# A change to a kernel

A Trainium2 kernel in raw Bass. Each change is traced through the code before it is run; then its result is given, and at the end why.

## The inputs

From the reference program:

~~~python
kernel_name = 'mk_flamingo_gated_d2_seqx_r8_1c8099'
~~~

The reference program's inputs, by name, type and shape:

~~~text
x: float32 [8, 128, 128]
ctx_1024: float32 [8, 128, 128]
mask_BxS2_bf0: bool [8, 128]
g_xattn: float32 [2]
g_ffn: float32 [2]
L0_xattn_Wq: float32 [128, 1024]
L0_xattn_Wk: float32 [128, 1024]
L0_xattn_Wv: float32 [128, 1024]
L0_xattn_Wo: float32 [1024, 128]
L0_xattn_bo: float32 [128]
L0_ffn_gate_w: float32 [12, 128]
L0_ffn_expert_bias: float32 [12]
L0_ffn_w1: float32 [8, 256, 128]
L0_ffn_w2: float32 [8, 128, 256]
L1_xattn_Wq: float32 [128, 128]
L1_xattn_bq: float32 [128]
L1_xattn_Wk: float32 [128, 128]
L1_xattn_bk: float32 [128]
L1_xattn_Wv: float32 [128, 128]
L1_xattn_bv: float32 [128]
L1_xattn_Wo: float32 [128, 128]
L1_xattn_bo: float32 [128]
L1_ffn_router_w: float32 [128, 8]
L1_ffn_router_b: float32 [8]
L1_ffn_routed_w1: float32 [8, 128, 64]
L1_ffn_routed_w3: float32 [8, 128, 64]
L1_ffn_routed_w2: float32 [8, 64, 128]
L1_ffn_shared_w1: float32 [2, 128, 64]
L1_ffn_shared_w3: float32 [2, 128, 64]
L1_ffn_shared_w2: float32 [2, 64, 128]
~~~

## The kernel

This version passes the check below. Parts that the changes do not touch are left out, as marked.

~~~python
import math
from contextlib import ExitStack
import numpy as np
import concourse.bass as bass
from concourse import mybir
F32 = mybir.dt.float32
F32R = mybir.dt.float32r
BF16 = mybir.dt.bfloat16
U8 = mybir.dt.uint8
ALU = mybir.AluOpType
ACT = mybir.ActivationFunctionType
X = mybir.AxisListType.X
P = 128
B = 8
T = B * P
HALF = T // 2
HB = B // 2
# ... lines 18 to 35 left out
def ring_order():
    uses = [("k", 0, 0), ("k", 0, 1), ("t", 0, 0), ("v", 0, 0), ("q", 0, 0), ("q", 0, 1), ("v", 0, 1)]
    for u in range(UNITS):
        s = u // 2 + 1
        if s < STEPS:
            uses += ([("k", s, 0), ("q", s, 0), ("k", s, 1)] if u % 2 == 0 else
                     [("q", s, 1), ("v", s, 0), ("v", s, 1)])
        uses += {4: [("t", 0, 1)], 12: [("t", 1, 0)], 13: [("l", 0, 0)], 14: [("k1", 0), ("k1", 1)],
                 15: [("v1", 0), ("v1", 1)]}.get(u, [])
        uses += {8: [("y0", 0, 0)], 9: [("y0", 0, 1)]}.get(u, [])
    for n in range(N0):
        uses += {0: [("y0", 1, 0)], 1: [("y0", 1, 1)], 4: [("t", 1, 1)], 5: [("l", 0, 1)], 10: [("t", 2, 0), ("q1", 0)],
                 13: [("a", 0, 0), ("a", 0, 1)], 14: [("a", 1, 0), ("a", 1, 1)], 15: [("m", 0)]}.get(n, [])
    uses += [("a", 2, 0), ("a", 2, 1), ("w", 0), ("t", 2, 1), ("m", 1), ("q1", 1), ("o", 0), ("m", 2)]
# ... lines 50 to 63 stand in the diff
SPARE = [("s", 0, 0), ("s", 0, 1), ("t", 0, 0)]
AREAS = [("s", 1, 0), ("s", 1, 1), ("t", 0, 1)]
for seq in range(1, B):
    AREAS += [("s", seq + 1, 0), ("s", seq + 1, 1)] if seq + 1 < B else []
    AREAS += [("t", seq, 0), ("t", seq, 1)]
AREA = {name: k for k, name in enumerate(AREAS)}
def build(nc, x, ctxT, mask, g_x, g_f, w0, wo0, bo0, gw0, gb0, f0w1, f0w2,
          wqk1, bqk1, wv1, bv1, wo1, bo1, gw1, gb1, f1w13, f1w2,
          ident, causal, k_rows, zeros, pairs, rev0, rev1, out):
    with ExitStack() as ctx:
        def sb(name, shape, dt=F32):
            return ctx.enter_context(nc.sbuf_tensor(name, shape, dt))
        def sem(name):
            return ctx.enter_context(nc.semaphore(name))
        x_sb = sb("x_sb", [P, B, P])
# ... lines 79 to 90 left out
        maskb = sb("maskb", [P, B, P], BF16)
        warm_sb = sb("warm_sb", [P, 512], BF16)
        row_of = sb("row_of", [P, 4, 32])
        tanh_g = sb("tanh_g", [P, 4])
# ... lines 95 to 97 left out
        xn = sb("xn", [P, B, P])
# ... lines 99 to 101 left out
        stats = sb("stats", [P, B, 6])
        mv = sb("mv", [P, B, 2])
        var_eps = sb("var_eps", [P, B])
        neg_half = sb("neg_half", [P, B])
        rstd = sb("rstd", [P, B])
# ... lines 107 to 117 left out
        v1pad = arena_f[:, 0:4 * T].rearrange("p (b i n) -> p b i n", b=B, i=4)
# ... lines 119 to 132 left out
        wo1_sb = sb("wo1_sb", [P, P])
# ... lines 134 to 141 left out
        oT1 = sb("oT1", [P, T])
# ... lines 143 to 145 left out
        gate0 = sb("gate0", [P, B, E0])
        gate1 = sb("gate1", [P, HB, 2, 32])
        wzero = sb("wzero", [P, B])
# ... lines 149 to 167 left out
        def seqs(h):
            return slice(HB * h, HB * (h + 1))
        def batch(b):
            return slice(P * b, P * (b + 1))
        def by_seq(ap):
            return ap.rearrange("p (b k) -> p b k", b=HB)
        def nth(n, h):
            return 2 * n + h + 1
        def area(*name):
            return MB if name in SPARE else SLOT[AREA[name] % 3]
        in_x = [sem("in_x0"), sem("in_x1")]
        in_ctx = [sem("in_ctx0"), sem("in_ctx1")]
        in_id, in_mask, in_misc, in_r0, in_f0, in_f0w2, in_wo, in_w1, in_wv1, in_r1, in_f1, in_f1w2 = (
            sem(n) for n in ("in_id", "in_mask", "in_misc", "in_r0", "in_f0", "in_f0w2", "in_wo", "in_w1", "in_wv1",
                             "in_r1", "in_f1", "in_f1w2"))
        in_rows = sem("in_rows")
        in_w0 = [sem("in_w0a"), sem("in_w0b")]
        consts, ctx_hi, ctx_lo, mask_done, tanh_done, bog_done, bqk_done = (
            sem(n) for n in ("consts", "ctx_hi", "ctx_lo", "mask_done", "tanh_done", "bog_done", "bqk_done"))
        w_first = sem("w_first")
        w_hi, w_lo, f0_his, f0_los, f1_his, f1_los, w1_his, w1_los = (
            sem(n) for n in ("w_hi", "w_lo", "f0_his", "f0_los", "f1_his", "f1_los", "w1_his", "w1_los"))
        full = [sem("full0"), sem("full1")]
        logit_in = sem("logit_in")
        q_ready, k_ready, v_ready = sem("q_ready"), sem("k_ready"), sem("v_ready")
        scores, masked, maxed, shifted, turned, expd, o_full, o_sum, o_done = (
            sem(n) for n in ("scores", "masked", "maxed", "shifted", "turned", "expd", "o_full", "o_sum", "o_done"))
        stat, rstds, normed_, hi_, lo_, flat_, biased, res = (
            sem(n) for n in ("stat", "rstd", "xn", "xhi", "xlo", "xflat", "biased", "res"))
        diff, ediff, gated = ([sem(f"{n}{i}") for i in range(2)] for n in ("diff", "ediff", "gated"))
        h_full, hid_done, y_full, added = (sem(n) for n in ("h_full", "hid_done", "y_full", "added"))
        k1_his, k1_los, v1_done, v1_clear, v1_pad, k_moved = (
            sem(n) for n in ("k1_his", "k1_los", "v1_done", "v1_clear", "v1_pad", "k_moved"))
        warm_set = sem("warm_set")
        row_made, row_sent = sem("row_made"), sem("row_sent")
        k_sent, q_sent = sem("k_sent"), sem("q_sent")
        q1_his, q1_los, placed = sem("q1_his"), sem("q1_los"), sem("placed")
        q_moved = [sem(f"q_moved{i}") for i in range(2)]
        slot_full = [sem(f"slot_full{i}") for i in range(3)]
        maxed1, shifted1, expd1, o_copied, o_sum1, o_done1 = (
            sem(n) for n in ("maxed1", "shifted1", "expd1", "o_copied", "o_sum1", "o_done1"))
# ... lines 209 to 214 stand in the diff
            c = order[name]
            c[1] += 1
            ins.then_inc(c[0], 1)
            eng.wait_ge(c[0], c[1])
        def ring(name):
            return MB[:, USE[name] % 2, :]
        def wait_full(eng, name):
            eng.wait_ge(full[USE[name] % 2], USE[name] // 2 + 1)
# ... lines 223 to 229 stand in the diff
                    "b": (up1, 2 * a + 2)}[kind]
        def area_read(kind, b, j):
            return (maxed1 if kind == "s" else expd1), 2 * b + j + 1
        def wait_area(eng, *name):
            if name in SPARE:
# ... lines 235 to 245 left out
        def _(sp):
# ... lines 247 to 249 left out
            sp.dma_start(x_sb[:, seqs(0), :], xt[:, seqs(0), :]).then_inc(in_x[0], 16)
# ... lines 251 to 254 left out
            sp.dma_start(x_sb[:, seqs(1), :], xt[:, seqs(1), :]).then_inc(in_x[1], 16)
# ... lines 256 to 277 left out
            sp.dma_start(wo1_sb[:], wo1).then_inc(in_wv1, 16)
# ... lines 279 to 314 left out
            for k in range(4):
                sp.wait_ge(fin, k + 1)
                sp.dma_start(ot[:, 2 * k:2 * k + 2, :], xn[:, 2 * k:2 * k + 2, :]).then_inc(stored, 16)
            sp.wait_ge(stored, 64)
        @block.gpsimd
        def _(pool):
# ... lines 321 to 323 left out
            def rstd_of(n, h):
                pool.wait_ge(stat, nth(n, h))
                if n == h == 0:
                    pool.wait_ge(consts, 1)
                link(pool, "pool", g.tensor_scalar(var_eps[:, seqs(h)], mv[:, seqs(h), 1], EPS, None, ALU.add))
                g.tensor_tensor(rstd[:, seqs(h)], var_eps[:, seqs(h)], neg_half[:, seqs(h)], ALU.pow
                                ).then_inc(rstds, 1)
# ... lines 331 to 340 left out
            def split_f1(piece):
                sl = slice(320 * piece, 320 * (piece + 1))
                pool.wait_ge(f1_his, piece + 1)
                g.tensor_tensor(f1_lo[:, sl], ew_raw[:, sl], f1_hi[:, sl].bitcast(F32), ALU.subtract
                                ).then_inc(f1_los, 1)
            def add_bias(n, h):
                pool.wait_ge(normed_, HB * nth(n, h))
                pool.wait_ge(bog_done, 2)
                g.tensor_tensor(x_sb[:, seqs(h), :], x_sb[:, seqs(h), :],
                                bog[:, n // 2].unsqueeze(1).to_broadcast([P, HB, P]), ALU.add).then_inc(biased, 1)
            def shift(u, b):
# ... lines 352 to 357 stand in the diff
            def best_difference(n, h):
                pool.wait_ge(diff[n], h + 1)
                g.tensor_tensor(rs[:, 3, :], euler[:], rs[:, 2, :], ALU.pow).then_inc(ediff[n], 1)
            g.memset(warm_sb[:], 0.0).then_inc(warm_set, 1)
            const(neg_half[:], -0.5)
            g.memset(gate1[:], 0.0).then_inc(gate_clear, 1)
            g.memset(k1_lo.bitcast(F32), 0.0).then_inc(row_made, 1)
            rstd_of(0, 0)
# ... lines 366 to 373 left out
            hooks = {0: [lambda: split_w0(2, 0), lambda: split_w0(2, 1)],
                     2: [lambda: rstd_of(0, 1), lambda: split_w0(3, 0), lambda: split_w0(3, 1)],
                     3: [lambda: add_bias(0, 0)], 5: [lambda: add_bias(0, 1)],
                     6: [lambda: split_f0(0)], 7: [lambda: split_f0(1)], 8: [lambda: split_f0(2)],
                     9: [lambda: split_f0(3)], 10: [lambda: rstd_of(1, 0)], 14: [lambda: best_difference(0, 0)]}
            for u in range(UNITS):
                shift(u, 0)
                shift(u, 1)
                for hook in hooks.get(u, ()):
                    hook()
            rstd_of(1, 1)
            best_difference(0, 1)
            rstd_of(2, 0)
# ... lines 387 to 396 stand in the diff
            best_difference(1, 0)
            rstd_of(3, 1)
            best_difference(1, 1)
        @block.scalar
        def _(act):
            sc = nc.scalar
            def split_ctx(h):
                act.wait_ge(in_ctx[h], 16)
                sc.activation(ctxT_hi[:, half(h)], ctx_f[:, half(h)], ACT.Copy).then_inc(ctx_hi, 1)
            def split_w0(gr, part):
                sl = slice(0, 512) if part == 0 else slice(512, 768)
                act.wait_ge(in_w0[gr % 2], 16 * (gr // 2 + 1))
                sc.activation(w0_hi[:, gr, sl], w0_raw[:, gr % 2, sl], ACT.Copy).then_inc(w_hi, 1)
            def split_f0(piece):
                sl = slice(512 * piece, 512 * (piece + 1))
                act.wait_ge(in_f0, 16)
                sc.activation(f0_hi[:, sl], ew_raw[:, sl], ACT.Copy).then_inc(f0_his, 1)
            def split_f1(piece):
                sl = slice(320 * piece, 320 * (piece + 1))
                act.wait_ge(in_f1, 16)
                if piece == 0:
                    act.wait_ge(k_sent, 48)
                sc.activation(f1_hi[:, sl], ew_raw[:, sl], ACT.Copy).then_inc(f1_his, 1)
            def split_w1(j):
                sl = slice(P * j, P * (j + 1))
                act.wait_ge(in_w1, 32)
                sc.activation(w1_hi[:, sl], w1_raw[:, sl], ACT.Copy, scale=SCALE1 if j == 0 else 1.0
                              ).then_inc(w1_his, 1)
            def xnT_hi_copy(n, h):
                name = ("t", n, h)
                wait_full(act, name)
                sc.activation(xnT_hi[:, half(h)], ring(name), ACT.Copy).then_inc(hi_, 1)
            def queries0(s, p):
# ... lines 430 to 433 left out
                ins = sc.activation(qT[:, s % 2, p, :], ring(name), ACT.Copy, scale=SCALE0)
                ins.then_inc(q_ready, 1)
            def keys0(s, p):
# ... lines 437 to 440 left out
                ins = sc.activation(kT[:, s % 2, p, :], ring(name), ACT.Copy)
                ins.then_inc(k_ready, 1)
            def values0(s, w):
# ... lines 444 to 447 left out
                ins = sc.activation(v0[:, s % 2, 2 * w:2 * w + 2, :], ring(name).rearrange("p (b n) -> p b n", b=2),
                                    ACT.Copy)
                ins.then_inc(v_ready, 1)
            def exp0(u, b):
# ... lines 452 to 454 left out
                sc.activation(PT[:, b], TP[:, b, :].rearrange("p (h q) -> p h q", h=H4), ACT.Exp).then_inc(expd, 1)
            def keys1(h):
# ... lines 457 to 460 left out
                sc.activation(k1_hi[:, half(h)], ring(name), ACT.Identity, bias=bqk[:, 1:2]).then_inc(k1_his, 1)
            def key_rows():
                act.wait_ge(in_rows, 16)
                act.wait_ge(row_made, 1)
                sc.activation(k1_hi, k1_lo.bitcast(F32), ACT.Identity, bias=k_rows_sb[:, 0:1]).then_inc(row_made, 1)
            def queries1(h):
# ... lines 467 to 470 left out
                sc.activation(q1_hi[:], ring(name), ACT.Identity, bias=bqk[:, 0:1]).then_inc(q1_his, 1)
            def values1(h, i):
# ... lines 473 to 475 left out
                sc.activation(v1pad[:, :, i].rearrange("p b (j d) -> p b j d", j=4)[:, *heads],
                              v1f[:].rearrange("p b (j d) -> p b j d", j=4)[:, *heads], ACT.Copy).then_inc(v1_pad, 1)
            def silu0(n, c):
# ... lines 479 to 482 left out
                sc.activation(hid[:, n % 2, c, :], bank[:, c, :], ACT.Silu).then_inc(hid_done, 1)
            def place_queries(i):
                name = ("p", i)
                wait_full(act, name)
                sc.activation(q1s[:, i, half(1)], ring(name), ACT.Copy).then_inc(placed, 1)
            def exp1(b, j):
                wait_area(act, "t", b, j)
                if b > 2:
                    wait_full(act, ("o", b - 3))
                elif b == j == 0:
                    act.wait_ge(full[USE["y0", 1, 1] % 2], USE["y0", 1, 1] // 2 + 1)
# ... lines 494 to 499 stand in the diff
                if b > 1:
                    act.wait_ge(o_done1, b - 1)
                sc.activation(o_sb[:, b % 2], ring(name)[:, 0:2 * P], ACT.Copy).then_inc(o_copied, 1)
            def silu_1(n):
# ... lines 504 to 507 left out
                sc.activation(hid[:, n % 2, 0, :], bank[:, 0, :], ACT.Silu).then_inc(silu1, 1)
            def gates_hi(h):
# ... lines 510 to 515 left out
                sc.activation(gateT[0:64, :], ring(name)[0:64, :], ACT.Copy).then_inc(gate_hi, 1)
            def select_rows():
                act.wait_ge(in_pairs, 16)
                sc.activation(sel, sel_raw, ACT.Copy).then_inc(pairs_done, 1)
# ... lines 520 to 534 left out
            sc.activation(tanh_g[:], gates_in[:], ACT.Tanh).then_inc(tanh_done, 1)
            hooks = {0: [lambda: split_w0(2, 0), lambda: split_w0(2, 1)], 2: [lambda: split_w0(3, 0), lambda: split_w0(3, 1)],
# ... lines 537 to 540 left out
            for u in range(UNITS):
# ... lines 542 to 553 left out
                for hook in hooks.get(u, ()):
                    hook()
# ... lines 556 to 558 left out
            hooks = {4: [lambda: xnT_hi_copy(1, 1)],
                     6: [lambda: values1(0, 0), lambda: values1(0, 1)], 7: [lambda: values1(0, 2), lambda: values1(0, 3)],
                     8: [lambda: values1(1, 0), lambda: values1(1, 1)], 9: [lambda: values1(1, 2), lambda: values1(1, 3)], 10: [lambda: xnT_hi_copy(2, 0)], 11: [lambda: queries1(0)], 12: [select_rows]}
            for n in range(N0):
                silu0(n, 0)
                silu0(n, 1)
                for hook in hooks.get(n, ()):
                    hook()
            exp1(0, 0)
            exp1(0, 1)
            xnT_hi_copy(2, 1)
            queries1(1)
            copy_outputs(0)
            exp1(1, 0)
# ... lines 573 to 587 stand in the diff
            hooks = {1: [lambda: gates_hi(0)], 2: [lambda: xnT_hi_copy(3, 1)], 5: [lambda: gates_hi(1)]}
            for n in range(N1):
                silu_1(n)
                for hook in hooks.get(n, ()):
                    hook()
        @block.vector
        def _(dve):
            v = nc.vector
            def statistics(n, h):
                if n == 0:
                    dve.wait_ge(in_x[h], 16)
                for b in range(HB * h, HB * (h + 1)):
                    ins = v.bn_stats(stats[:, b, :], x_sb[:, b, :])
# ... lines 601 to 604 left out
            def normed(n, h):
                dve.wait_ge(rstds, nth(n, h))
                dve.wait_ge(stat, nth(n, h))
                for b in range(HB * h, HB * (h + 1)):
                    v.scalar_tensor_tensor(xn[:, b, :], x_sb[:, b, :], mv[:, b, 0:1], rstd[:, b:b + 1].to_broadcast([P, P]),
                                           ALU.subtract, ALU.mult).then_inc(normed_, 1)
            def xnT_lo_copy(n, h):
                name = ("t", n, h)
                dve.wait_ge(hi_, nth(n, h))
                if n % 2:
                    v.tensor_copy(xnT[:], ring(name)).then_inc(flat_, 1)
                ins = v.tensor_tensor(xnT_lo[:, half(h)], ring(name), xnT_hi[:, half(h)].bitcast(F32), ALU.subtract)
                ins.then_inc(lo_, 1)
# ... lines 618 to 626 left out
            def make_mask(h):
                dve.wait_ge(in_mask, 32)
                v.scalar_tensor_tensor(maskb[:, seqs(h), :], by_seq(mask_u8[:, half(h)]), MASKED,
                                       causal_sb[:].unsqueeze(1).to_broadcast([P, HB, P]), ALU.mult, ALU.min
                                       ).then_inc(mask_done, 1)
            def output_bias():
                dve.wait_ge(tanh_done, 1)
                for n in range(2):
                    v.tensor_scalar(bog[:, n], bo_sb[:, n], tanh_g[:, n:n + 1], None, ALU.mult).then_inc(bog_done, 1)
            def add_mask(u, b):
# ... lines 637 to 641 left out
                v.tensor_tensor(S_sb[:, b].rearrange("p (r a) k -> p r a k", r=2),
                                SP[:, :, 2 * P * b:2 * P * (b + 1)].rearrange("p r (a k) -> p r a k", a=2),
                                maskb[:, HB * h + 2 * w + b, :].unsqueeze(1).unsqueeze(1).to_broadcast([P, 2, 2, P]), ALU.add
# ... lines 645 to 650 left out
            def normalise(u):
# ... lines 652 to 659 left out
                v.transpose(R[:].rearrange("p (m r) -> p m r", r=32),
                            rsumT[:].rearrange("p b c -> p (b c)").unsqueeze(2).to_broadcast([P, 8, 32])).then_inc(o_sum, 1)
                dve.wait_ge(o_sum, 3 * u + 3)
                if u >= 8:
                    wait_full(dve, ("y0", 0, w))
# ... lines 665 to 680 stand in the diff
                t_ = lambda k: rt[:, k, :, 0:ne]
                wide = lambda ap: ap.unsqueeze(2).to_broadcast([P, HB, ne])
                over = lambda r: r[:].unsqueeze(1).to_broadcast([P, HB, ne])
                L = logit[:, :, 0:ne]
                def first_best(src, best, onehot):
                    link(dve, "dve", v.tensor_reduce(rs[:, best, :], src, X, ALU.max))
                    link(dve, "dve", v.tensor_tensor(t_(2), src, wide(rs[:, best, :]), ALU.is_equal))
                    link(dve, "dve", v.tensor_tensor(t_(2), t_(2), over(rev_sb[n]), ALU.mult))
                    link(dve, "dve", v.tensor_reduce(rs[:, 7, :], t_(2), X, ALU.max))
                    link(dve, "dve", v.tensor_tensor(t_(onehot), t_(2), wide(rs[:, 7, :]), ALU.is_equal))
                if 0 in parts:
                    name = ("l", n, h)
                    wait_full(dve, name)
                    if h == 0:
                        dve.wait_ge((in_r0, in_r1)[n], 48)
                    v.tensor_tensor(L, ring(name)[:, 0:HB * ne].rearrange("p (b e) -> p b e", e=ne), over(gb_sb[n]), ALU.add
                                    ).then_inc(logit_in, 1)
                    dve.wait_ge(logit_in, nth(n, h))
                    first_best(L, 0, 0)
                if 1 in parts:
                    link(dve, "dve", v.scalar_tensor_tensor(t_(3), t_(0), -3.0e38, L, ALU.mult, ALU.add))
                    first_best(t_(3), 1, 1)
                    v.tensor_tensor(rs[:, 2, :], rs[:, 1, :], rs[:, 0, :], ALU.subtract).then_inc(diff[n], 1)
            def route_gates(n, h):
                ne = E0 if n == 0 else E1
                t_ = lambda k: rt[:, k, :, 0:ne]
                wide = lambda ap: ap.unsqueeze(2).to_broadcast([P, HB, ne])
                dve.wait_ge(ediff[n], h + 1)
                link(dve, "dve", v.tensor_scalar(rs[:, 4, :], rs[:, 3, :], 1.0, None, ALU.add))
                link(dve, "dve", v.reciprocal(rs[:, 5, :], rs[:, 4, :]))
                if n == 0:
                    link(dve, "dve", v.tensor_scalar(rs[:, 5, :], rs[:, 5, :], tanh_g[:, 2:3], None, ALU.mult))
                link(dve, "dve", v.tensor_tensor(rs[:, 6, :], rs[:, 5, :], rs[:, 3, :], ALU.mult))
                v.tensor_tensor(t_(4), t_(0), wide(rs[:, 5, :]), ALU.mult)
                link(dve, "dve", v.tensor_tensor(t_(5), t_(1), wide(rs[:, 6, :]), ALU.mult))
                if n == 1 and h == 1:
                    wait_full(dve, ("g", 0))
                if n == 0:
                    v.tensor_tensor(gate0[:, seqs(h), :], t_(4), t_(5), ALU.add).then_inc(gated[n], 1)
                else:
                    if h == 0:
                        dve.wait_ge(gate_clear, 1)
                    twice = [t_(k).unsqueeze(2).to_broadcast([P, HB, 2, ne]) for k in (4, 5)]
                    v.tensor_tensor(gate1[:, :, :, 0:ne], *twice, ALU.add).then_inc(gated[n], 1)
                if n == 0:
                    dve.wait_ge(gated[0], h + 1)
                    link(dve, "dve", v.tensor_reduce(wzero[:, seqs(h)], gate0[:, seqs(h), E0F:E0], X, ALU.add))
                    for b in range(HB * h, HB * (h + 1)):
                        ins = v.scalar_tensor_tensor(x_sb[:, b, :], xn[:, b, :], wzero[:, b:b + 1], x_sb[:, b, :],
                                                     ALU.mult, ALU.add)
                    link(dve, "dve", ins)
            def expert0(n):
# ... lines 733 to 736 left out
                for t in range(HB):
                    b = HB * h + t
                    ins = v.scalar_tensor_tensor(x_sb[:, b, :], OC[:, n % 2, batch(t)], gate0[:, b, e:e + 1], x_sb[:, b, :],
                                                 ALU.mult, ALU.add)
# ... lines 741 to 748 left out
            def split_w1(j):
                sl = slice(P * j, P * (j + 1))
                dve.wait_ge(w1_his, j + 1)
                v.scalar_tensor_tensor(w1_lo[:, sl], w1_raw[:, sl], SCALE1 if j == 0 else 1.0, w1_hi[:, sl].bitcast(F32),
                                       ALU.mult, ALU.subtract).then_inc(w1_los, 1)
# ... lines 754 to 765 left out
            def values1(h):
# ... lines 767 to 769 left out
                ins = v.tensor_tensor(v1f[:, seqs(h), :], by_seq(ring(name)),
                                      bv1_sb[:].unsqueeze(1).to_broadcast([P, HB, P]), ALU.add)
                ins.then_inc(v1_done, 1)
            def max1(b, j):
                wait_area(dve, "s", b, j)
                ins = v.tensor_reduce(NM[:].rearrange("p (j r) -> p j r", r=32)[:, 2 * j:2 * j + 2, 24:28],
                                      area("s", b, j)[:].rearrange("p j (i k) -> p j i k", i=4), X, ALU.max, negate=True)
                ins.then_inc(maxed1, 1)
            def shift1(b):
# ... lines 779 to 781 left out
                v.tensor_tensor(q1s[:, :, batch(b)], q1s[:, :, batch(b)].bitcast(F32),
                                ring(name)[:, 0:P].unsqueeze(1).to_broadcast([P, 4, P]), ALU.add).then_inc(shifted1, 1)
            def normalise1(b):
                dve.wait_ge(o_copied, b + 1)
                v.transpose(sumT[:], o_sb[:, b % 2, P:2 * P].rearrange("p (c r) -> p c r", r=32)).then_inc(o_sum1, 1)
                dve.wait_ge(o_sum1, 3 * b + 1)
                v.reciprocal(rsum1[:], sumT[:, :, 0:4]).then_inc(o_sum1, 1)
                dve.wait_ge(o_sum1, 3 * b + 2)
                if b > 1:
                    dve.wait_ge(o_done1, b - 1)
                v.transpose(R1[:, b % 2].rearrange("p (c i d) -> p c i d", c=4, i=4),
                            rsum1[:].unsqueeze(3).to_broadcast([P, 4, 4, DH1])).then_inc(o_sum1, 1)
                if b == B - 1:
                    dve.wait_ge(o_sum1, 3 * (b + 1))
                    dve.wait_ge(o_done1, b)
                    v.tensor_tensor(oT1[:, batch(b)], o_sb[:, b % 2, 0:P], R1[:, b % 2], ALU.mult).then_inc(o_done1, 1)
            def hidden1(n):
# ... lines 799 to 803 left out
                ins = v.tensor_tensor(hid[:, n % 2, 1, :], hid[:, n % 2, 0, :], bank[:, 1, :], ALU.mult)
                if c == C1 - 1:
                    ins.then_inc(up1, 2)
                else:
# ... lines 808 to 810 left out
                    v.tensor_tensor(hid[:, n % 2, 1, :], hid[:, n % 2, 1, :], ring(("b", n)), ALU.mult).then_inc(up1, 1)
            def gates_lo(h):
                dve.wait_ge(gate_hi, h + 1)
                v.tensor_tensor(gateT[32:64, :], ring(("g", h))[32:64, :], gateT[32:64, :].bitcast(F32), ALU.subtract
                                ).then_inc(gate_lo, 1)
            def finish(h, w):
                b = HB * h + 2 * w
                dve.wait_ge(y1_full, C1 * (h + 1))
                v.scalar_tensor_tensor(xn[:, b:b + 2, :], TP[:, h, 2 * P * w:2 * P * (w + 1)].rearrange("p (b d) -> p b d", b=2),
                                       tanh_g[:, 3:4], x_sb[:, b:b + 2, :], ALU.mult, ALU.add).then_inc(fin, 1)
# ... lines 821 to 823 left out
            normed(0, 0)
            split_w0(1)
            xnT_lo_copy(0, 0)
            make_mask(0)
            hooks = {1: [lambda: split_ctx(1)], 2: [lambda: statistics(0, 1), output_bias], 3: [lambda: normed(0, 1)],
                     4: [lambda: xnT_lo_copy(0, 1)], 5: [lambda: make_mask(1)],
                     10: [lambda: stats_after(1, 0), bias_qk],
                     11: [lambda: split_w1(0), lambda: split_w1(1), lambda: normed(1, 0)],
                     12: [lambda: xnT_lo_copy(1, 0)], 13: [lambda: route_best(0, 0, (0,))],
                     14: [lambda: route_best(0, 0, (1,)), lambda: keys1(0), lambda: keys1(1)],
# ... lines 834 to 840 stand in the diff
                tile_max(u, 1)
                if u:
                    normalise(u - 1)
# ... lines 844 to 850 stand in the diff
                     9: [lambda: xnT_lo_copy(2, 0), lambda: queries1(0)], 12: [lambda: max1(0, 0)],
                     13: [lambda: max1(0, 1)], 14: [lambda: shift1(0)]}
            dve.wait_ge(consts, 6)
            for n in range(N0):
                expert0(n)
                for hook in hooks.get(n, ()):
                    hook()
            stats_of_sum(1)
            max1(1, 0)
            normed(2, 1)
            max1(1, 1)
            xnT_lo_copy(2, 1)
            shift1(1)
# ... lines 864 to 891 stand in the diff
                    hook()
            finish(1, 0)
            finish(1, 1)
        @block.tensor
        def _(pe):
            mm = nc.tensor.matmul
# ... lines 898 to 907 left out
            def three(out_, w, m, start=True, stop=True):
                mm(out_, w[0], m[0], start=True, stop=False)
                mm(out_, w[0], m[1], start=False, stop=False)
                return mm(out_, w[1], m[0], start=False, stop=True)
            def keep_clock(dst, times):
                for _ in range(times):
                    ins = mm(dst, warm_sb[:, 0:P], warm_sb[:, 0:dst.shape[-1]], start=True, stop=True)
                return ins
            def fill_wait(b):
                name = ("w", b)
                done(name, keep_clock(take(name)[:, 0:256], 12))
            def xn_transposes(n, h):
                name = ("t", n, h)
                bank = take(name)
                pe.wait_ge(normed_, HB * nth(n, h))
                if n == h == 0:
                    pe.wait_ge(in_id, 16)
                for b in range(HB):
                    ins = nc.tensor.transpose(bank[:, batch(b)], xn[:, HB * h + b, :], id_sb[:])
                done(name, ins)
# ... lines 928 to 941 left out
            def queries0(s, p):
# ... lines 943 to 945 left out
                if g == 0:
                    pe.wait_ge(lo_, nth(0, h))
                c = slice(P * p, P * (p + 1))
                done(name, three(bank, (w0_hi[:, g, c], w0_lo[:, g, c]), (xnT_hi[:, half(h)], xnT_lo[:, half(h)])))
            def values0(s, w):
# ... lines 951 to 954 left out
                for b in range(2):
                    o = batch(HB * h + 2 * w + b)
# ... lines 957 to 1008 left out
            def logits(n, h):
# ... lines 1010 to 1012 left out
                pe.wait_ge(flat_, nth(n, h))
# ... lines 1014 to 1017 left out
            def hidden0(n):
                h, e = n // E0F, n % E0F
                if n == 0:
                    pe.wait_ge(f0_los, 4)
                    pe.wait_ge(masked, 2 * UNITS)
                    pe.wait_ge(lo_, nth(1, 0))
# ... lines 1024 to 1027 left out
                if n == E0F:
                    pe.wait_ge(lo_, nth(1, 1))
# ... lines 1030 to 1058 left out
            def queries1(h):
                name = ("q1", h)
                bank = take(name)
                pe.wait_ge(lo_, nth(2, h))
                done(name, three(bank, (w1_hi[:, 0:P], w1_lo[:, 0:P]), (xnT_hi[:, half(h)], xnT_lo[:, half(h)])))
            def spread_queries(i):
# ... lines 1065 to 1069 left out
                mm(bank, head_sel[rows, 0], q1_hi[rows, :], start=True, stop=False)
                done(name, mm(bank, head_sel[rows, 1], q1_lo[rows, :], start=False, stop=True))
# ... lines 1072 to 1088 left out
            def scores1(b, j):
                name = ("s", b, j)
                bank = area_for(*name)
                pe.wait_ge(k_moved, 16)
                wait_queries(pe, b)
                last = [None, None]
                for i in range(4):
                    for r in range(2):
                        rows = slice(32 * (2 * j + r), 32 * (2 * j + r + 1))
                        last[r] = mm(bank[:, r, batch(i)], q1s[rows, i, batch(b)], k1s[rows, i, batch(b)],
                                     start=True, stop=True)
                area_done(name, last)
            def turned1(b, j):
                name = ("t", b, j)
                bank = area_for(*name)
                pe.wait_ge(shifted1, b + 1)
                last = [None, None]
                for i in range(4):
                    for r in range(2):
                        rows = slice(32 * (2 * j + r), 32 * (2 * j + r + 1))
                        last[r] = mm(bank[:, r, batch(i)], k1s[rows, i, batch(b)], q1s[rows, i, batch(b)],
                                     start=True, stop=True)
                area_done(name, last)
# ... lines 1112 to 1116 left out
            def values_of(b):
# ... lines 1118 to 1120 left out
                for i in range(4):
                    for j in range(4):
                        rows = slice(32 * j, 32 * (j + 1))
                        mm(bank[rows, 0:P], v1pad[:, b, i, rows], PT1[b % 3][:, j, i, :], start=(i == 0), stop=(i == 3))
            def sums_of(b):
                name = ("o", b)
                for i in range(4):
                    for j in range(4):
                        rows = slice(32 * j, 32 * (j + 1))
                        ins = mm(ring(name)[rows, P:2 * P], row_of[:, i, :], PT1[b % 3][:, j, i, :],
                                 start=(i == 0), stop=(i == 3))
                done(name, ins)
# ... lines 1133 to 1144 stand in the diff
                if n == 0:
                    pe.wait_ge(f1_los, 4)
                    pe.wait_ge(lo_, nth(3, 0))
                    pe.wait_ge(*area_read("t", B - 2, 1))
                elif n == 1:
                    pe.wait_ge(*area_read("t", B - 1, 0))
                elif n > 1:
                    pe.wait_ge(up1, 2 * (n - 1))
                    if n == C1:
                        pe.wait_ge(lo_, nth(3, 1))
# ... lines 1155 to 1158 left out
            def expert1(n):
# ... lines 1160 to 1162 left out
                if n == 0:
                    pe.wait_ge(in_f1w2, 16)
                    pe.wait_ge(*area_read("t", B - 1, 1))
                for t in range(HB):
                    ins = mm(TP[:, h, batch(t)], hid[:, n % 2, 1, batch(t)], f1_w2[:, c, :],
                             start=(first and t == 0), stop=last, skip_group_check=True)
                ins.then_inc(y1_full, 1)
# ... lines 1170 to 1177 stand in the diff
                done(name, ins)
            def spread_gates(n):
                name = ("b", n)
                bank = take(name)
                pe.wait_ge(pairs_done, 1)
                pe.wait_ge(gate_lo, n // C1 + 1)
                c = pair1(n)
                done(name, mm(bank, pair_sel[:, c, :], gateT[:], start=True, stop=True))
            pe.wait_ge(warm_set, 1)
            keep_clock(SP[:, 0, :], 20)
            keys0(0, 0)
            keys0(0, 1)
            xn_transposes(0, 0)
# ... lines 1191 to 1194 left out
            hooks = {4: [lambda: xn_transposes(0, 1)], 12: [lambda: xn_transposes(1, 0)], 13: [lambda: logits(0, 0)],
                     14: [lambda: keys1(0), lambda: keys1(1)], 15: [lambda: values1(0), lambda: values1(1)]}
            pe.wait_ge(consts, 8)
            for u in range(UNITS + 1):
# ... lines 1199 to 1215 left out
                for hook in hooks.get(u, ()):
                    hook()
# ... lines 1218 to 1225 left out
            hooks = {0: [lambda: output0(1, 0)], 1: [lambda: output0(1, 1)], 4: [lambda: xn_transposes(1, 1)],
                     5: [lambda: logits(0, 1)], 10: [lambda: xn_transposes(2, 0)], 14: [lambda: scores1(0, 1)],
                     15: [lambda: maxima1(0), lambda: scores1(1, 0)]}
            mid = {10: [lambda: queries1(0)], 13: [lambda: scores1(0, 0)]}
            for n in range(N0):
                for hook in hooks.get(n, ()):
                    hook()
                if n + 1 < N0:
                    hidden0(n + 1)
# ... lines 1235 to 1241 stand in the diff
            fill_wait(0)
            xn_transposes(2, 1)
            maxima1(1)
            scores1(2, 0)
            scores1(2, 1)
            queries1(1)
            outputs1(0)
            turned1(1, 0)
            turned1(1, 1)
            maxima1(2)
            scores1(3, 0)
            scores1(3, 1)
            spread_queries(0)
            spread_queries(1)
            turned1(2, 0)
            spread_queries(2)
            turned1(2, 1)
            spread_queries(3)
            for b in range(3, B):
# ... lines 1261 to 1275 stand in the diff
            outputs1(B - 2)
            xn_transposes(3, 0)
# ... lines 1278 to 1296 stand in the diff
                if n == 4:
                    gates_turn(1)
                expert1(n)
def kernel(**inp):
    import numpy as np
# ... lines 1302 to 1339 left out
    out = nc.dram_tensor("out_x", (B, P, P), F32, kind="ExternalOutput").ap()
# ... lines 1341 to 1343 left out
~~~

## The check

Each version is built for the chip and then run in the instruction-level simulator with its race detector on. The run must end, and the outputs must be finite and agree with the reference within bounds. A version can fail by a data race, a semaphore race, a deadlock, NaN or inf, wrong values, a read of memory that it has not written, or a refusal by the build. The simulator fills memory that was never written with NaN and refuses most reads of bytes that still belong to an earlier tile. The race detector takes semaphore waits and drains, with what follows from them, as order. Queue order serves between TensorE's matmuls and transposes, except in the row-tile case below; on another engine it does not order a compute instruction's write after an earlier compute instruction's read, whatever the distance. It also counts as data races, when nothing orders them, two engines on one PSUM bank and 32-partition quadrant, reads included; two matmuls from different row tiles of one tiling mode into one bank and quadrant; and two Pool instructions in which different Q7 cores both read or both write the same 16 partitions, the cores being counted from each operand's start partition. A wait on an engine's compute instruction covers its earlier compute instructions. Most reads of SBUF or PSUM bytes last written under another tensor's name are refused, padding included.

## Change 1, to the kernel above

~~~diff
--- before.py
+++ after.py
@@ -50,14 +50,14 @@
     uses += [("p", i) for i in range(4)]
     for b in range(3, B):
         uses.append(("m", b))
-        uses += {7: [("y1", 0, 0), ("y1", 0, 1)]}.get(b, [])
+        uses += {6: [("y1", 0)]}.get(b, [])
         uses.append(("o", b - 2))
     uses += [("o", B - 2), ("t", 3, 0), ("o", B - 1), ("l", 1, 0)]
-    uses += [("y1", 1, 0), ("y1", 1, 1), ("g", 0), ("b", 1), ("t", 3, 1)]
+    uses += [("y1", 1), ("g", 0), ("b", 1)]
     for n in range(2, N1):
         if pair1(n) < C1 - 1:
             uses.append(("b", n))
-        uses += {2: [("l", 1, 1)], 4: [("g", 1)]}.get(n, [])
+        uses += {2: [("t", 3, 1)], 3: [("l", 1, 1)], 4: [("g", 1)]}.get(n, [])
     return uses
 RING = ring_order()
 USE = {name: k for k, name in enumerate(RING)}
@@ -209,6 +209,7 @@
         gate_clear = sem("gate_clear")
         gate_hi, gate_lo, pairs_done, in_pairs = sem("gate_hi"), sem("gate_lo"), sem("pairs_done"), sem("in_pairs")
         h1_full, silu1, up1, y1_full = (sem(n) for n in ("h1_full", "silu1", "up1", "y1_full"))
+        scaled = sem("scaled")
         fin, stored = sem("fin"), sem("stored")
         order = {e: [sem(f"{e}_order"), 0] for e in ("dve", "pool")}
         def link(eng, name, ins):
@@ -223,7 +224,7 @@
         def ring_read(kind, a, b=0):
             return {"k": (k_ready, 2 * a + b + 1), "q": (q_ready, 2 * a + b + 1), "v": (v_ready, 2 * a + b + 1),
                     "t": (lo_, nth(a, b)), "l": (logit_in, nth(a, b)),
-                    "y0": (res, 2 * a + b + 1), "y1": (res, 4 + 2 * a + b + 1),
+                    "y0": (res, 2 * a + b + 1), "y1": (res, 6) if a else (scaled, 1),
                     "k1": (k1_los, a + 1), "v1": (v1_done, a + 1), "q1": (q1_los, a + 1),
                     "m": (shifted1, a + 1), "o": (o_copied, a + 1), "g": (gate_lo, a + 1),
                     "p": (placed, a + 1), "a": ((maxed1, 1), (maxed1, 2), (expd1, 1))[a if kind == "a" else 0],
@@ -352,6 +353,9 @@
                 pool.wait_ge(maxed, 2 * u + b + 1)
                 g.tensor_tensor(S_sb[:, b], S_sb[:, b], nmax[:, b].unsqueeze(2).to_broadcast([P, H4, P]), ALU.add
                                 ).then_inc(shifted, 1)
+            def residual1():
+                pool.wait_ge(scaled, 1)
+                g.tensor_tensor(x_sb[:, seqs(0), :], x_sb[:, seqs(0), :], xn[:, seqs(0), :], ALU.add).then_inc(res, 1)
             def normalise1(b):
                 pool.wait_ge(o_sum1, 3 * (b + 1))
                 g.tensor_tensor(oT1[:, batch(b)], o_sb[:, b % 2, 0:P], R1[:, b % 2], ALU.mult).then_inc(o_done1, 1)
@@ -387,10 +391,13 @@
             add_bias(2, 0)
             rstd_of(2, 1)
             hooks = {0: [lambda: add_bias(2, 1)], 2: [lambda: split_f1(0), lambda: split_f1(1)],
-                     3: [lambda: split_f1(2), lambda: split_f1(3)], 7: [lambda: rstd_of(3, 0)]}
+                     3: [lambda: split_f1(2), lambda: split_f1(3)]}
             for b in range(B):
                 for hook in hooks.get(b, ()):
                     hook()
+                if b == B - 2:
+                    residual1()
+                    rstd_of(3, 0)
                 if b > 1:
                     normalise1(b - 2)
             normalise1(B - 2)
@@ -494,6 +501,10 @@
                 ins = sc.activation(PT1[b % 3][:, 2 * j:2 * j + 2], area("t", b, j)[:].rearrange("p j (i q) -> p j i q", i=4),
                                     ACT.Exp)
                 ins.then_inc(expd1, 1)
+            def scale_output():
+                name = ("y1", 0)
+                wait_full(act, name)
+                sc.activation(xn[:, seqs(0), :], by_seq(ring(name)), ACT.Copy, scale=tanh_g[:, 1:2]).then_inc(scaled, 1)
             def copy_outputs(b):
                 name = ("o", b)
                 wait_full(act, name)
@@ -573,15 +584,15 @@
             exp1(1, 1)
             for i in range(4):
                 place_queries(i)
-            hooks = {2: [lambda: split_f1(0), lambda: split_f1(1)], 3: [lambda: split_f1(2), lambda: split_f1(3)]}
+            hooks = {2: [lambda: split_f1(0), lambda: split_f1(1)], 3: [lambda: split_f1(2), lambda: split_f1(3)],
+                     6: [scale_output]}
             for b in range(2, B):
                 for hook in hooks.get(b, ()):
                     hook()
-                if 2 < b < B - 1:
+                if b > 2:
                     copy_outputs(b - 2)
                 exp1(b, 0)
                 exp1(b, 1)
-            copy_outputs(B - 3)
             copy_outputs(B - 2)
             xnT_hi_copy(3, 0)
             copy_outputs(B - 1)
@@ -665,16 +676,22 @@
                 v.tensor_tensor(oT[:, 2 * g:2 * g + 2, 2 * P * w:2 * P * (w + 1)],
                                 OC[:, 0, :].rearrange("p (a q) -> p a q", a=2),
                                 R[:].unsqueeze(1).to_broadcast([P, 2, 2 * P]), ALU.mult).then_inc(o_done, 1)
-            def residual(n, h, w):
-                name = ("y0" if n == 0 else "y1", h, w)
+            def residual(h, w):
+                name = ("y0", h, w)
                 b = HB * h + 2 * w
                 wait_full(dve, name)
-                dve.wait_ge(biased, nth(n, h))
+                dve.wait_ge(biased, nth(0, h))
                 ins = v.scalar_tensor_tensor(x_sb[:, b:b + 2, :], ring(name)[:, 0:2 * P].rearrange("p (b d) -> p b d", b=2),
-                                             tanh_g[:, n:n + 1], x_sb[:, b:b + 2, :], ALU.mult, ALU.add)
+                                             tanh_g[:, 0:1], x_sb[:, b:b + 2, :], ALU.mult, ALU.add)
                 ins.then_inc(res, 1)
+            def residual1():
+                name = ("y1", 1)
+                wait_full(dve, name)
+                dve.wait_ge(biased, nth(1, 1))
+                v.scalar_tensor_tensor(x_sb[:, seqs(1), :], by_seq(ring(name)), tanh_g[:, 1:2], x_sb[:, seqs(1), :],
+                                       ALU.mult, ALU.add).then_inc(res, 1)
             def stats_after(n, h):
-                dve.wait_ge(res, 2 * nth(n // 2, h))
+                dve.wait_ge(res, 2 * (h + 1) if n == 1 else 5 + h)
                 statistics(n, h)
             def route_best(n, h, parts=(0, 1)):
                 ne = E0 if n == 0 else E1
@@ -834,7 +851,7 @@
                      15: [lambda: values1(0), lambda: values1(1), lambda: route_gates(0, 0)]}
             for u in range(UNITS):
                 if u in (9, 10):
-                    residual(0, 0, u - 9)
+                    residual(0, u - 9)
                 add_mask(u, 0)
                 tile_max(u, 0)
                 add_mask(u, 1)
@@ -844,7 +861,7 @@
                 for hook in hooks.get(u, ()):
                     hook()
             normalise(UNITS - 1)
-            hooks = {0: [lambda: residual(0, 1, 0)], 1: [lambda: residual(0, 1, 1), lambda: stats_after(1, 1)],
+            hooks = {0: [lambda: residual(1, 0)], 1: [lambda: residual(1, 1), lambda: stats_after(1, 1)],
                      2: [lambda: normed(1, 1)], 3: [lambda: xnT_lo_copy(1, 1)],
                      4: [lambda: route_best(0, 1, (0,))], 5: [lambda: route_best(0, 1, (1,))],
                      6: [lambda: route_gates(0, 1)], 7: [lambda: stats_of_sum(0)], 8: [lambda: normed(2, 0)],
@@ -864,28 +881,28 @@
             max1(2, 0)
             queries1(1)
             max1(2, 1)
-            mid = {7: [lambda: residual(1, 0, 0), lambda: residual(1, 0, 1),
-                                                       lambda: stats_after(3, 0)]}
-            late = {7: [lambda: normed(3, 0)]}
             for b in range(2, B):
                 shift1(b)
-                if b + 1 < B:
-                    max1(b + 1, 0)
-                    max1(b + 1, 1)
-                for hook in mid.get(b, ()):
-                    hook()
-                normalise1(b - 2)
-                for hook in late.get(b, ()):
-                    hook()
+                if b == B - 1:
+                    normalise1(b - 3)
+                    normed(3, 0)
+                    normalise1(b - 2)
+                    break
+                max1(b + 1, 0)
+                max1(b + 1, 1)
+                if b == B - 2:
+                    stats_after(3, 0)
+                else:
+                    normalise1(b - 2)
+            xnT_lo_copy(3, 0)
             normalise1(B - 2)
-            xnT_lo_copy(3, 0)
+            route_best(1, 0)
             normalise1(B - 1)
-            route_best(1, 0)
-            residual(1, 1, 0)
-            residual(1, 1, 1)
-            hooks = {0: [lambda: route_gates(1, 0), lambda: stats_after(3, 1), lambda: gates_lo(0), lambda: normed(3, 1)], 1: [lambda: xnT_lo_copy(3, 1)],
-                     2: [lambda: route_best(1, 1)], 3: [lambda: route_gates(1, 1)], 4: [lambda: gates_lo(1)],
-                     5: [lambda: finish(0, 0), lambda: finish(0, 1)]}
+            route_gates(1, 0)
+            hooks = {0: [residual1, lambda: gates_lo(0), lambda: stats_after(3, 1)], 1: [lambda: normed(3, 1)],
+                     2: [lambda: xnT_lo_copy(3, 1), lambda: route_best(1, 1)], 3: [lambda: route_gates(1, 1)],
+                     4: [lambda: gates_lo(1)],
+                     6: [lambda: finish(0, 0), lambda: finish(0, 1)]}
             for n in range(N1):
                 hidden1(n)
                 for hook in hooks.get(n, ()):
@@ -1133,12 +1150,12 @@
             def outputs1(b):
                 values_of(b)
                 sums_of(b)
-            def output1(h, w):
-                name = ("y1", h, w)
+            def output1(h):
+                name = ("y1", h)
                 bank = take(name)
-                pe.wait_ge(o_done1, HB * h + 2 * w + 2)
-                for b in range(2):
-                    ins = mm(bank[:, batch(b)], oT1[:, batch(HB * h + 2 * w + b)], wo1_sb[:], start=True, stop=True)
+                pe.wait_ge(o_done1, HB * (h + 1))
+                for b in range(HB):
+                    ins = mm(bank[:, batch(b)], oT1[:, batch(HB * h + b)], wo1_sb[:], start=True, stop=True)
                 done(name, ins)
             def hidden1(n):
                 h, c = n // C1, pair1(n)
@@ -1170,8 +1187,6 @@
             def gates_turn(h):
                 name = ("g", h)
                 bank = take(name)
-                if h == 0:
-                    keep_clock(bank[:, 256:512], 10)
                 pe.wait_ge(gated[1], h + 1)
                 for b in range(HB):
                     ins = nc.tensor.transpose(bank[0:64, batch(b)], gate1[:, b].rearrange("p g e -> p (g e)"), id_sb[:])
@@ -1235,7 +1250,6 @@
                 for hook in mid.get(n, ()):
                     hook()
                 expert0(n)
-            hooks = {7: [lambda: output1(0, 0), lambda: output1(0, 1)]}
             scores1(1, 1)
             turned1(0, 0)
             turned1(0, 1)
@@ -1261,15 +1275,11 @@
                 maxima1(b)
                 if b + 1 < B:
                     scores1(b + 1, 0)
-                for hook in hooks.get(b, ()):
-                    hook()
-                if b == B - 1:
-                    turned1(b, 0)
-                    turned1(b, 1)
-                    outputs1(b - 2)
-                    break
+                if b == B - 2:
+                    output1(0)
                 values_of(b - 2)
-                scores1(b + 1, 1)
+                if b + 1 < B:
+                    scores1(b + 1, 1)
                 sums_of(b - 2)
                 turned1(b, 0)
                 turned1(b, 1)
@@ -1278,19 +1288,19 @@
             outputs1(B - 1)
             logits(1, 0)
             hidden1(0)
-            output1(1, 0)
-            output1(1, 1)
+            output1(1)
             hidden1(1)
             expert1(0)
             gates_turn(0)
             hidden1(2)
             spread_gates(1)
-            xn_transposes(3, 1)
             expert1(1)
             for n in range(2, N1):
                 if pair1(n) < C1 - 1:
                     spread_gates(n)
                 if n == 2:
+                    xn_transposes(3, 1)
+                if n == 3:
                     logits(1, 1)
                 if n + 1 < N1:
                     hidden1(n + 1)
~~~

### Trace

1. The hunks in order.
 - `ring_order`: `y1` becomes one entry per half, `("y1",0)` at b=6 and `("y1",1)` after `("l",1,0)`. `t 3 1` moves to n=2 and `l 1 1` to n=3.
 - New semaphore `scaled`. The `y1` entry of `ring_read` becomes `(scaled,1)` for half 0 and `(res,6)` for half 1.
 - Pool: new `residual1` (x_sb half 0 += xn half 0, `res`). `rstd_of(3,0)` moves to b=6.
 - ScalarE: new `scale_output` (ring bank to xn half 0), and `copy_outputs(5)` before `exp1(7,*)`.
 - VectorE: `residual` serves layer 0 only, and a new `residual1` serves half 1. `stats_after` gets new counts, and the order of the b loop and tail changes.
 - TensorE: `output1(h)` does four matmuls into one bank, `keep_clock` leaves `gates_turn`, and the transposes and logits of half 1 move.

2. Does TensorE take the ring in the listed order? From b=5 the list reads m5,o3,m6,y1(0),o4,m7,o5,o6,t30,o7,l10,y1(1),g0,b1, then b2,t31,b3,l11,b4,g1. TensorE at b=6 runs `maxima1(6)`, `scores1(7,0)`, `output1(0)`, `values_of(4)`, which is m6,y1,o4. At b=7 it gives m7,o5. The tail gives o6,t30,o7,l10, then `output1(1)`, `gates_turn(0)`, `spread_gates(1)`. In the loop n=2 gives b2,t31, n=3 gives b3,l11, and n=4 gives b4,g1. The orders agree, so slot parity and `full` counts agree. The bodies of `take` and `pair1` are left out; the calls use them as before.

3. Can b=6 deadlock? `output1(0)` needs the reader of o3, `o_copied` 4 (ScalarE, b=5), and `o_done1 >= 4` (Pool `normalise1(3)` at its b=5, fed by VectorE `normalise1(3)` at its b=5). Both precede. ScalarE at b=6 runs `scale_output` first and raises `scaled`. Pool at b=6 waits `scaled`, adds, and raises `res` to 5. VectorE runs `shift1(6)`, `max1(7,0)`, `max1(7,1)`, then `stats_after(3,0)` with count 5+0=5. `max1(7,1)` needs `scores1(7,1)`, behind `values_of(4)`, whose take needs m6 read, `shifted1` 7, already issued. Its area index is 24, which needs 21, t50, read by `exp1(5,0)`. `stat` then reaches 7 and Pool's `rstd_of(3,0)` runs, followed by its `normalise1(4)`.

4. Does the postponed VectorE `normalise1(4)` starve anyone? It runs at b=7 after `shift1(7)`. That needs m7, whose take needs `scaled` 1. `normalise1(4)` needs `o_copied` 5, made by ScalarE right after `scale_output` with o4 full and `o_done1 >= 3`. Pool's `normalise1(4)` waits `o_sum1` 15 and gives `o_done1` 5, which `copy_outputs(6)` needs later. `normed(3,0)` needs `rstds` 7, step 3. `normalise1(5)` needs `o_copied` 6: `copy_outputs(5)` waits for o5, whose take needs `o_copied` 5. On ScalarE `copy_outputs(5)` now precedes `exp1(7,*)`, and TensorE sends o5 before `turned1(7,*)`, in the same order. No cycle appears.

5. The tail. `xnT_lo_copy(3,0)` now precedes VectorE `normalise1(6)`. It needs `hi_` 7, hence `copy_outputs(6)` (`o_done1` 5) and t30 (`o_copied` 6, `normed_` 28). All exist. `route_best(1,0)` before `normalise1(7)` needs l10: its take wants `lo_` 7, and o7 before it wants `o_copied` 7. `route_gates(1,0)` needs Pool's `best_difference(1,0)`, behind Pool `normalise1(6)`, whose `o_sum1` 21 VectorE raised before `route_best`. `output1(1)` needs `o_done1` 8 from VectorE `normalise1(7)` and `o_copied` 8. Both come without VectorE having entered its last loop.

6. The last loop. After `hidden1(0)`, VectorE's `residual1` waits for y1(1), sent before TensorE `hidden1(1)`. `gates_lo(0)` needs g0, whose take needs `logit_in` 3 and whose data need `gated[1]` 1, both already raised. b1's take needs `res` 6, from that `residual1`. t31's take needs b1 read, `up1` 4, from VectorE `hidden1(1)`, and `normed(3,1)` follows it in hook 1. Its `rstds` 8 comes from Pool once `stats_after(3,1)` has run. l11 at n=3 needs `lo_` 8 and `flat_` 4 from hook 2, and b3 needs `up1` 6. `route_best(1,1)` in hook 2 waits for l11. TensorE reaches it through `expert1(2)`, for which `hidden1(2)` precedes hook 2. g1 needs `logit_in` 4 and `gated[1]` 2 from hooks 2 and 3. The cycle question closes.

7. Is `res` raced, now that two engines raise it? VectorE raises 1 to 4, Pool 5, VectorE 6. Pool's follows `scaled`, hence TensorE's `output1(0)`, after all y0 waits on that queue. VectorE's sixth follows its own wait for 5. `stats_after(1,h)` uses 2(h+1), as before, and `stats_after(3,1)` waits for 6. No wait can be met by a wrong increment.

8. xn half 0 as scratch. `scale_output` writes it after `normed(2,0)` and `xn_transposes(2,0)`. The latter's completion reached ScalarE through `wait_full` in `xnT_hi_copy(2,0)`. Pool reads it after `scaled`. `normed(3,0)` overwrites it only after `rstds` 7, a Pool instruction after the add; VectorE also waited `res` 5. All four sequences are written, 4x128 from a 512-column bank fully covered by four matmuls.

9. Does Pool's `residual1` lack the dropped wait on `biased`? Its x_sb half 0 was written by Pool's own `add_bias(2,0)`, and the Trainium skill's GPSIMD page says consecutive Pool instructions are no barrier between cores. The chain `scaled`, full y1(0), `o_done1 >= 4` passes through Pool `normalise1(3)`, later than that add, so it is covered. Partitions coincide too. VectorE's earlier x_sb reads precede this chain as well.

10. Does ScalarE read `tanh_g`, its own earlier write, unordered? VectorE's `output_bias` waits `tanh_done`, and later VectorE increments such as `shifted1` reach TensorE and through `full` reach ScalarE. That orders it. The Trainium skill's ScalarE page allows a [128,1] scale operand and PSUM input; Pool touches only SBUF. VectorE `residual1` has one PSUM input.

11. Other storage. `rt`/`rs` reuse by `route_best(1,1)` follows `gates_lo(0)`, which descends from `gated[1]` 1. `finish(0,*)` at hook 6 waits `y1_full` C1 and writes xn half 0 long after `xn_transposes(3,0)` was consumed. Removing `keep_clock` drops only columns that the transposes overwrite on rows 0 to 63, the only rows read. The four `output1` matmuls each start and stop on own columns, so clearing bits harms none.

12. Weighing. No fault followed from the printed lines. The riskiest access is Pool's in-place add without `biased`; `pe.wait_ge(o_done1, HB * (h + 1))` closes it, and `dve.wait_ge(rstds, nth(n, h))` closes the reuse of xn. The forecast is a pass, with residual doubt over left-out lines.

Verdict before the run: it passes the check (chance of passing: 86 in 100).

### Result

The version passed the check.

## Why change 1 passed

A near version deadlocked:

~~~text
DeadlockException: Deadlock detected!
simulate(): machine quiescent with 20 timeline(s) still parked — deadlock:
  core 0 I-110: parked on SemWait { wait: SyncWait { sync_type: semaphore, id: 203, ant_name: Some("fin"), wait_mode: sem_ge_imm, wait_value: Some(1), wait_reg: None }, receive_overhead_ns: 0 }
  core 0 I-1724: parked on SemWait { wait: SyncWait { sync_type: semaphore, id: 156, ant_name: Some("biased"), wait_mode: sem_ge_imm, wait_value: Some(6), wait_reg: None }, receive_overhead_ns: 7 }
[cut]
~~~

From that version to this one:

~~~diff
--- before.py
+++ after.py
@@ -688,5 +688,5 @@
                 name = ("y1", 1)
                 wait_full(dve, name)
-                dve.wait_ge(biased, nth(2, 1))
+                dve.wait_ge(biased, nth(1, 1))
                 v.scalar_tensor_tensor(x_sb[:, seqs(1), :], by_seq(ring(name)), tanh_g[:, 1:2], x_sb[:, seqs(1), :],
                                        ALU.mult, ALU.add).then_inc(res, 1)
~~~

The tightest place is the new VectorE `residual1` and its `dve.wait_ge(biased, nth(1, 1))`. By the code, `nth(n, h)` is `2 * n + h + 1`, so this waits for 4.

`biased` rises by one per `add_bias`, and the printed Pool calls are four: `add_bias(0, 0)`, `add_bias(0, 1)`, `add_bias(2, 0)` and `add_bias(2, 1)`. The total is 4, so the wait covers the last addition to `x_sb` half 1 and can be met. The argument counts calls (layer 1 is `n // 2`), not the statistics index 2 given to `add_bias`. The old `residual` had the same count through `nth(n, h)` with n=1.

The near version wrote `nth(2, 1)`, which is 6. Its message shows I-1724 parked on `biased` with `wait_value: Some(6)`, the value of the changed line. Four increments never reach 6, so VectorE stops there. `fin` is raised only by `finish`, later on VectorE. I-110, parked on `fin` at 1, is likely the first output store and a consequence.

The deciding rule comes from the code: a wait above the sum of all increments never ends. The message confirms it.

On a chip. No chip run of this version is shown, and a pass in the simulator leaves that open.

The trace in hindsight. The forecast was right. The slot and cycle counts of steps 3 to 6 carried the pass. The gap is in step 6: it has `residual1` wait for y1(1) and skips its second wait, on `biased`, which is 4 against four increments. Step 9 treats `biased` only for the Pool add, so the line on which the near version hung was not counted. Steps 2 and 6 rest on the left-out bodies of `take` and `pair1`, as step 2 partly admits. The pass settles the doubt over left-out lines for the simulator's check.

To carry over. When a helper with an indexed semaphore wait is split or rewritten with literal indices, evaluate the index to a number and compare it with the count of all increments that the producer's calls make.
